# A change to a kernel

A Trainium2 kernel in raw Bass. Each change is traced through the code before it is run; then its result is given, and at the end why.

## The kernel

This version passes the check below. Parts that the changes do not touch are left out, as marked.

~~~python
from collections import defaultdict
from contextlib import ExitStack
import concourse.bass as bass
from concourse import mybir
F32 = mybir.dt.float32
ALU = mybir.AluOpType
ACT = mybir.ActivationFunctionType
AX_X = mybir.AxisListType.X
P = 128
BANK = 512
TAPS = 4
EPS = 1e-5
DMA_RING_BYTES = 1024
N_DECAY = 3
N_DRIVE = 3
N_B_ROW = 2
N_H_T = 3
N_SIDE = 5
N_EW = 3
CHAN_CONV_W, CHAN_CONV_B, CHAN_B_DT, CHAN_D, CHAN_A = 0, 4, 5, 6, 7
class Plan:
    def __init__(self):
        self.slots = defaultdict(list)
        self.at = {}
    def put(self, engine, slot, piece, *index):
        self.slots[engine, slot].append((piece, index))
    def close(self, first, end):
        self.first, self.end = first, end
        for (engine, slot) in self.slots:
            assert first <= slot < end, (engine, slot)
        count = defaultdict(int)
        for engine in ("pe", "dve", "act", "pool", "sp"):
            for slot in range(first, end):
                for piece, index in self.slots[engine, slot]:
                    count[piece] += 1
                    assert (piece, index) not in self.at, (piece, index)
                    self.at[piece, index] = count[piece]
    def nth(self, piece, *index):
        return self.at[piece, index]
    def of(self, engine, slot):
        return self.slots[engine, slot]
    def spread(self, steps, start, end):
        total = sum(cost for cost, _ in steps)
        spent = 0.0
        for cost, pieces in steps:
            slot = start + int(spent * (end - start) / total)
            for lag, engine, piece, *index in pieces:
                self.put(engine, slot + lag, piece, *index)
            spent += cost
class Waiter:
    def __init__(self, engine):
        self.e = engine
        self.known = {}
    def wait_ge(self, sem, value):
        if value > self.known.get(id(sem), 0):
            self.e.wait_ge(sem, value)
            self.known[id(sem)] = value
def norm_steps(kind, index, tiles):
    steps = [(0.7, [(0, "dve", "ln_stats", kind, index, j)]) for j in range(tiles // 2)]
    steps.append((0.7, [(0, "dve", "ln_var", kind, index), (0, "pool", "ln_rstd", kind, index)]))
    steps.append((0.7, []))
    steps += [(0.7, [(0, "dve", "ln_apply", kind, index, j)]) for j in range(tiles // 2)]
    return steps
# ... lines 64 to 103 left out
def mix_steps(b, EC, NH, HC, TB, DC, NX, QB, NB):
# ... lines 105 to 107 left out
    for s in range(NH):
# ... lines 109 to 115 left out
        for c in range(EC):
            j = s * EC + c
            pieces = [(0, "pe", "y_turn", b, s, c), (1, "dve", "y_add", b, s, c), (1, "pool", "gate", b, s, c)]
            if j + 2 < NH * EC:
                pieces.append((1, "sp", "dx_half_load", b, j + 2))
# ... lines 121 to 125 left out
    steps += [(0.7, []), (0.7, [])]
    steps += norm_steps("post", b, TB)
    steps += [(0.7, [(0, "dve", "res_add", b, j)]) for j in range(TB // 2)]
    steps.append((0.3, [(0, "sp", "x1_store", b)]))
    steps += norm_steps("pre", b, TB)
    for c in range(DC):
        for s in range(NH):
            steps.append((0.7, [(0, "pe", "xn2_turn", b, c, s), (1, "act", "xn2_copy", b, c, s)]))
    steps += [(0.7, [])]
    routing = [(1.5, [(0, "pe", "router_mm", b)]),
               (0.5, [(0, "dve", "peak", b), (0, "act", "probs", b)]), (0.7, []),
               (0.5, [(0, "dve", "top1", b)]), (0.5, [(0, "dve", "top2", b)])]
    for q in range(TB // QB):
        routing.append((0.7, [(0, "pe", "mix_turn", b, q), (1, "act", "mix_copy", b, q)]))
    experts = []
    for x in range(NX):
        for g in range(NH):
            for m in range(HC):
                pieces = [(0, "pe", "h1_mm", b, x, g, m), (1, "act", "h1_bias", b, x, g, m)]
                if g == 0 and m == 0:
                    pieces = [(0, "sp", "ew_load", 2 * (b * NX + x) + 1)] + pieces
                if g == NH - 1 and m == HC - 1:
                    pieces.append((1, "sp", "ew_load", 2 * (b * NX + x) + 2))
                if m == HC - 1:
                    pieces.append((1, "act", "gelu", b, x, g))
                experts.append((2.0, pieces))
        for g in range(NH):
            for q in range(QB):
                experts.append((2.0, [(2, "pe", "eo_mm", b, x, g, q), (3, "dve", "eo_add", b, x, g, q)]))
    while routing or experts:
        if routing:
            steps.append(routing.pop(0))
# ... lines 158 to 165 left out
def mamba_moe(nc, x, w_in_t, chan, wx_t, wdt_t, w_out_t, router_w, router_b, w1, b1_t, w2, b2, out):
    NB, L, D = x.shape
    ED = w_out_t.shape[0]
    DTR = wdt_t.shape[1]
    NP = wx_t.shape[2]
    N = (NP - DTR) // 2
    NX = w1.shape[0]
    E = router_w.shape[1]
    H = w1.shape[2]
    NCH = chan.shape[1] // 2
    DC, EC, HC, TB, NH = D // P, ED // P, H // P, L // P, L // BANK
    QB = BANK // P
    assert ED == BANK and H == BANK and L % BANK == 0 and D % P == 0
    PAD = TAPS
    XZW = L + 2 * PAD
    UNITS = N * EC
    NW = 2 * NB
    NU = NW * UNITS
    TILES = N * TB
    plan = Plan()
    slot = 0
    head = prepare_steps(0, EC, NH, DC)
    first = -2 * len(head) - 40
    for i, (_, pieces) in enumerate(head):
        for lag, engine, piece, *index in pieces:
            plan.put(engine, first + 2 * i + lag, piece, *index)
    for w in range(NW):
        for c in range(EC):
            u = 2 * (w * UNITS + c)
            for s in range(NH):
                plan.put("pe", u - 12, "dt_mm", w, c, s)
                plan.put("act", u - 10, "dt_bias", w, c, s)
            plan.put("act", u - 8, "softplus", w, c)
            plan.put("dve", u - 6, "delta", w, c)
            plan.put("pool", u - 6, "u_mul", w, c)
        for n in range(N):
            gn = w * N + n
            plan.put("sp", max(2 * EC * (gn - 1) - 4, -10) if gn else -10, "b_row_load", gn)
        if w + 1 < NW:
            begin = 2 * (w * UNITS + (6 if w % 2 else 2))
            plan.spread(prepare_steps(w + 1, EC, NH, DC), begin, 2 * ((w + 1) * UNITS - 8) - 18)
    for b in range(NB):
        for j in range(TB):
            plan.put("sp", 2 * EC + ((2 * b + 1) * N + N - 1) * TB + j, "y_dump", b, j)
    plan.put("sp", first, "ew_load", 0)
    for b in range(NB - 1):
        begin = 2 * (2 * (b + 1) * UNITS + EC)
        plan.spread(mix_steps(b, EC, NH, HC, TB, DC, NX, QB, NB), begin, begin + 4 * UNITS - 24)
    tail = mix_steps(NB - 1, EC, NH, HC, TB, DC, NX, QB, NB)
    for i, (_, pieces) in enumerate(tail):
# ... lines 216 to 218 left out
    nth = plan.nth
# ... lines 220 to 234 left out
    ctx = ExitStack()
    with ctx:
        def sb(name, shape):
            return ctx.enter_context(nc.sbuf_tensor(name, shape, F32))
        def sem(name):
            return ctx.enter_context(nc.semaphore(name))
        w_in_sb = sb("w_in_sb", [P, DC, 2 * ED])
        wx_sb = sb("wx_sb", [P, 2, EC, NP])
        wdt_sb = sb("wdt_sb", [DTR, 2, ED])
        w_out_sb = sb("w_out_sb", [P, EC, D])
        chan_sb = sb("chan_sb", [P, EC, 2 * NCH])
# ... lines 246 to 250 left out
        b2_sb = sb("b2_sb", [NX, D])
        rank = sb("rank", [P, TB, E])
        minus_half = sb("minus_half", [P, TB])
        expert_w = sb("expert_w", [P, N_EW, DC * H])
        xu = sb("xu", [P, 2, EC, L])
        delta = sb("delta", [P, EC, L])
        h = sb("h", [P, 2, EC, L])
        b_row = sb("b_row", [P, N_B_ROW, L])
        drive = sb("drive", [P, N_DRIVE, L])
        decay = sb("decay", [P, N_DECAY, L])
        y = sb("y", [P, TB, ED])
        xn_t = sb("xn_t", [P, DC, L])
        dbc = sb("dbc", [NP, L])
        c_col = sb("c_col", [P, 2, TB, N])
        xn2_t = sb("xn2_t", [P, DC, L])
        acc = sb("acc", [P, TB, D])
        work = sb("work", [P, 2 * HC * BANK + L])
        prep_work = sb("prep_work", [P, L + XZW])
        norm_scratch = [(sb(f"stats{i}", [P, TB, 6]), sb(f"mv{i}", [P, TB, 2]), sb(f"rstd{i}", [P, TB]))
# ... lines 270 to 273 left out
        cand = sb("cand", [P, TB, E])
        peak = sb("peak", [P, TB])
        mix = sb("mix", [P, TB, NX])
        half = HC * BANK
        prep_half = prep_work[:, 0:L]
        prep_tokens = prep_half.rearrange("p (b d) -> p b d", d=D)
        xz_pad = prep_work[:, L:L + XZW]
        dx_buf = [prep_half, xz_pad[:, PAD:PAD + L]]
        tokens = work[:, 0:TB * D].rearrange("p (b d) -> p b d", b=TB)
        z_half = work[:, 0:half].rearrange("p (c t) -> p c t", c=EC)
        y_half = work[:, half:2 * half].rearrange("p (q e) -> p q e", q=QB)
        dx_half = work[:, 2 * half:2 * half + 2 * BANK].rearrange("p (k t) -> p k t", k=2)
        h1 = work[:, 0:2 * half].rearrange("p (g m t) -> p g m t", g=2, m=HC)
        mix_t = work[0:NX, 2 * half:2 * half + L]
        h_t = [ctx.enter_context(nc.psum_tensor(f"h_t{i}", [P, ED], F32)) for i in range(N_H_T)]
        side = [ctx.enter_context(nc.psum_tensor(f"side{i}", [P, BANK], F32)) for i in range(N_SIDE)]
        b_dram = nc.dram_tensor("b_dram", [2, N, L], F32, kind="Internal").ap()
        xn_dram = nc.dram_tensor("xn_dram", [2, P, DC * L], F32, kind="Internal").ap()
        xz_dram = nc.dram_tensor("xz_dram", [EC, P, L], F32, kind="Internal").ap()
        dx_dram = nc.dram_tensor("dx_dram", [2, EC, P, L], F32, kind="Internal").ap()
        y_dram = nc.dram_tensor("y_dram", [L, ED], F32, kind="Internal").ap()
        x1_dram = nc.dram_tensor("x1_dram", [P, TB * D], F32, kind="Internal").ap()
        done = {piece: sem("s_" + piece) for piece in sorted({p for p, _ in plan.at})
                if piece not in ("b_row_load", "y_dump", "ew_load", "dx_half_load", "dx_load", "dx_store")}
        const_in = sem("const_in")
        pool_set = sem("pool_set")
        ident_set = sem("ident_set")
        neg_a_set = sem("neg_a_set")
        decay_made = sem("decay_made")
        drive_made = sem("drive_made")
        scanned = sem("scanned")
        turned = sem("turned")
        summed = sem("summed")
        soft_step = sem("soft_step")
        var_step = sem("var_step")
        route_step = sem("route_step")
        b_row_in = [sem(f"b_row_in{i}") for i in range(N_B_ROW)]
        y_dumped = [sem(f"y_dumped{i}") for i in range(TB)]
        ew_in = [sem(f"ew_in{i}") for i in range(N_EW)]
        dx_half_in = [sem(f"dx_half_in{i}") for i in range(2)]
        dx_in = [sem(f"dx_in{i}") for i in range(2)]
        dx_out = [sem(f"dx_out{i}") for i in range(2)]
        N_CONST = 11
        consts_there = 16 * N_CONST
        def chan_col(d, c, k):
            return chan_sb[:, c, d * NCH + k:d * NCH + k + 1]
        def norm_io(kind, index):
            if kind == "prep":
                return prep_tokens, prep_tokens, norm_scratch[0]
            return acc, (tokens if kind == "pre" else acc), norm_scratch[1]
        def norm_last(kind, index):
            return nth("ln_apply", kind, index, 1 if kind == "prep" else TB // 2 - 1)
        def pe_program(pe):
            def free_bank(piece, index):
                if (piece, index) in bank_before:
                    reader, its = bank_before[piece, index]
                    pe.wait_ge(done[reader], nth(reader, *its))
                return side[bank_of[piece, index]]
            def turn_tile(i):
                gn, tb = divmod(i, TB)
                pe.wait_ge(ident_set, 2)
                pe.wait_ge(scanned, (gn + 1) * EC)
                if i >= N_H_T:
                    pe.wait_ge(summed, i - N_H_T + 1)
                for c in range(EC):
                    t = pe.e.transpose(h_t[i % N_H_T][:, c * P:(c + 1) * P],
                                       h[:, gn % 2, c, tb * P:(tb + 1) * P], ident[:, :])
                t.then_inc(turned, 1)
            def side_piece(piece, index):
                bank = free_bank(piece, index)
                if piece == "xn_turn":
                    b, s, c = index
                    pe.wait_ge(ident_set, 2)
# ... lines 347 to 419 left out
                elif piece == "eo_mm":
# ... lines 421 to 426 left out
                    for m in range(HC):
                        mm = pe.e.matmul(bank[:, 0:D], h1[:, g, m, q * P:(q + 1) * P], wo[:, m, :],
                                         start=(m == 0), stop=(m == HC - 1 and not with_bias))
                    if with_bias:
                        tb = g * QB + q
                        pe.wait_ge(done["mix_copy"], nth("mix_copy", b, TB // QB - 1))
                        mm = pe.e.matmul(bank[:, 0:D], mix_t[:, tb * P:(tb + 1) * P], b2_sb[:, :],
                                         start=False, stop=True)
                mm.then_inc(done[piece], 1)
            for s in range(plan.first, plan.end):
                i = s - (2 * EC - 2)
                if 0 <= i < NW * TILES:
                    turn_tile(i)
                for piece, index in plan.of("pe", s):
                    side_piece(piece, index)
        def dve_program(dve):
            def scan_unit(k):
                gn, c = divmod(k, EC)
                o, a, v = h[:, gn % 2, c, :], decay[:, k % N_DECAY, :], drive[:, k % N_DRIVE, :]
                if (gn // N) % 2:
                    o, a, v = h[:, gn % 2, c, ::-1], decay[:, k % N_DECAY, ::-1], drive[:, k % N_DRIVE, ::-1]
                dve.wait_ge(decay_made, k + 1)
                dve.wait_ge(drive_made, k + 1)
                if gn >= 2:
                    dve.wait_ge(turned, (gn - 1) * TB)
                dve.e.tensor_tensor_scan(o, a, v, 0.0, ALU.mult, ALU.add).then_inc(scanned, 1)
            def sum_tile(i):
                gn, tb = divmod(i, TB)
                w, n = divmod(gn, N)
                b, d = divmod(w, 2)
                c_n = c_col[:, w % 2, tb, n:n + 1]
                dve.wait_ge(turned, i + 1)
                dve.wait_ge(done["c_copy"], nth("c_copy", w, NH - 1))
                if d == 0 and n == 0:
                    if b:
                        dve.wait_ge(y_dumped[tb], 16 * b)
                    dve.e.tensor_scalar(y[:, tb, :], h_t[i % N_H_T][:, :], c_n, None, ALU.mult).then_inc(summed, 1)
                else:
                    dve.wait_ge(summed, i - TB + 1)
                    dve.e.scalar_tensor_tensor(out=y[:, tb, :], in0=h_t[i % N_H_T][:, :], scalar=c_n,
                                               in1=y[:, tb, :], op0=ALU.mult, op1=ALU.add).then_inc(summed, 1)
            def wide():
                return peak[:, :].rearrange("p (b a) -> p b a", a=1).to_broadcast([P, TB, E])
            steps = [0]
            def ordered(instruction):
                steps[0] += 1
                instruction.then_inc(route_step, 1)
                dve.wait_ge(route_step, steps[0])
            def first_of_largest(p, sel):
                ordered(dve.e.tensor_reduce(peak[:, :], p, AX_X, ALU.max))
                ordered(dve.e.tensor_tensor(cand[:, :, :], p, wide(), ALU.is_equal))
                ordered(dve.e.tensor_tensor(cand[:, :, :], cand[:, :, :], rank[:, :, :], ALU.mult))
                ordered(dve.e.tensor_reduce(peak[:, :], cand[:, :, :], AX_X, ALU.max))
                ordered(dve.e.tensor_tensor(sel, cand[:, :, :], wide(), ALU.is_equal))
            def side_piece(piece, index):
                if piece == "delta":
                    w, c = index
                    dve.wait_ge(done["softplus"], nth("softplus", w, c))
                    op = dve.e.scalar_tensor_tensor(out=delta[:, c, :], in0=delta[:, c, :], scalar=0.0,
                                                    in1=dx_buf[c % 2], op0=ALU.max, op1=ALU.add)
                elif piece == "ln_stats":
                    kind, at, j = index
                    src, dst, (stats, mv, rstd) = norm_io(kind, at)
                    if kind == "prep":
                        dve.wait_ge(done["tok_load"], 16 * nth("tok_load", *at))
                    elif kind == "post":
                        dve.wait_ge(done["out_copy"], nth("out_copy", at, TB - 1))
                    elif kind == "pre":
                        dve.wait_ge(done["res_add"], nth("res_add", at, TB // 2 - 1))
                    else:
                        dve.wait_ge(done["eo_add"], nth("eo_add", at, NX - 1, NH - 1, QB - 1))
                    for tb in (2 * j, 2 * j + 1):
                        op = dve.e.bn_stats(stats[:, tb, :], src[:, tb, :])
                elif piece == "ln_var":
                    kind, at = index
                    src, dst, (stats, mv, rstd) = norm_io(kind, at)
                    n = src.shape[1]
                    dve.wait_ge(done["ln_stats"], nth("ln_stats", kind, at, n // 2 - 1))
                    for tb in range(n):
                        op = dve.e.bn_aggr(mv[:, tb, :], stats[:, tb, :])
                    op.then_inc(var_step, 1)
                    dve.wait_ge(var_step, nth("ln_var", kind, at))
                    op = dve.e.tensor_scalar(rstd[:, 0:n], mv[:, 0:n, 1], EPS, None, ALU.add)
                elif piece == "ln_apply":
                    kind, at, j = index
                    src, dst, (stats, mv, rstd) = norm_io(kind, at)
                    dve.wait_ge(done["ln_rstd"], nth("ln_rstd", kind, at))
                    for tb in (2 * j, 2 * j + 1):
                        op = dve.e.tensor_scalar(dst[:, tb, :], src[:, tb, :], mv[:, tb, 0:1], rstd[:, tb:tb + 1],
# ... lines 516 to 545 left out
                elif piece == "peak":
                    b, = index
                    bank = side[bank_of["router_mm", index]]
                    dve.wait_ge(done["router_mm"], nth("router_mm", b))
                    ordered(dve.e.tensor_tensor(
                        logits[:, :, :], bank[:, 0:TB * E].rearrange("p (b e) -> p b e", b=TB),
# ... lines 552 to 554 left out
                elif piece == "top1":
                    b, = index
                    dve.wait_ge(done["probs"], nth("probs", b))
                    ordered(dve.e.tensor_reduce(peak[:, :], logits[:, :, :], AX_X, ALU.add))
                    ordered(dve.e.reciprocal(peak[:, :], peak[:, :]))
# ... lines 560 to 570 left out
                elif piece == "eo_add":
# ... lines 572 to 575 left out
                    if xp == 0:
                        dve.wait_ge(done["top2"], nth("top2", b))
                        dve.wait_ge(done["x1_store"], 16 * nth("x1_store", b))
                        op = dve.e.tensor_scalar(acc[:, tb, :], bank[:, 0:D], mix[:, tb, 0:1], None, ALU.mult)
                    else:
                        dve.wait_ge(done["eo_add"], nth("eo_add", b, xp - 1, g, q))
                        op = dve.e.scalar_tensor_tensor(out=acc[:, tb, :], in0=bank[:, 0:D],
                                                        scalar=mix[:, tb, xp:xp + 1], in1=acc[:, tb, :],
                                                        op0=ALU.mult, op1=ALU.add)
                elif piece == "fin_add":
                    b, j = index
                    dve.wait_ge(done["ln_apply"], norm_last("fin", b))
                    dve.wait_ge(done["x1_load"], 16 * nth("x1_load", b))
                    op = dve.e.tensor_tensor(acc[:, 2 * j:2 * j + 2, :], acc[:, 2 * j:2 * j + 2, :],
                                             tokens[:, 2 * j:2 * j + 2, :], ALU.add)
                op.then_inc(done[piece], 1)
            dve.wait_ge(const_in, consts_there)
            for s in range(plan.first, plan.end):
                k, odd = divmod(s, 2)
                if not odd and 0 <= k < NU:
                    scan_unit(k)
                i = s - 2 * EC
                if 0 <= i < NW * TILES:
                    sum_tile(i)
                for piece, index in plan.of("dve", s):
                    side_piece(piece, index)
        def act_program(act):
            def feed_decay(k):
                gn, c = divmod(k, EC)
                w, n = divmod(gn, N)
                act.wait_ge(neg_a_set, 3)
                act.wait_ge(done["delta"], nth("delta", w, c))
                if k >= N_DECAY:
                    act.wait_ge(scanned, k - N_DECAY + 1)
                act.e.activation(decay[:, k % N_DECAY, :], delta[:, c, :], ACT.Exp,
                                 scale=neg_a[:, c, w % 2, n:n + 1]).then_inc(decay_made, 1)
            def side_piece(piece, index):
                if piece == "xn_copy":
                    b, s, c = index
                    act.wait_ge(done["xn_turn"], nth("xn_turn", b, s, c))
                    if b >= 2:
                        act.wait_ge(done["z_mm"], nth("z_mm", b - 2, NH - 1, EC - 1))
                    op = act.e.copy(xn_t[:, c, s * BANK:(s + 1) * BANK], side[bank_of["xn_turn", index]][:, :])
                elif piece == "xz_copy":
                    b, c, s = index
                    act.wait_ge(done["proj"], nth("proj", b, c, s))
# ... lines 622 to 624 left out
                    elif b:
                        act.wait_ge(done["delta"], nth("delta", 2 * b - 1, EC - 1))
                    op = act.e.copy(xz_pad[:, PAD + s * BANK:PAD + (s + 1) * BANK], side[bank_of["proj", index]][:, :])
                elif piece == "tap0":
                    w, c = index
                    b, d = divmod(w, 2)
                    at = PAD + (TAPS - 1) * (1 if d else -1)
                    act.wait_ge(const_in, consts_there)
# ... lines 633 to 637 left out
                    if w >= 2:
                        act.wait_ge(drive_made, (w - 1) * UNITS)
                    op = act.e.activation(xu[:, d, c, :], xz_pad[:, at:at + L], ACT.Identity,
                                          scale=chan_col(d, c, CHAN_CONV_W), bias=chan_col(d, c, CHAN_CONV_B))
# ... lines 642 to 646 left out
                elif piece == "dbc_copy":
                    w, s = index
                    act.wait_ge(done["dbc_mm"], nth("dbc_mm", w, s))
                    if w:
                        act.wait_ge(done["dt_mm"], nth("dt_mm", w - 1, EC - 1, NH - 1))
                        act.wait_ge(done["b_store"], 16 * nth("b_store", w - 1))
                        act.wait_ge(done["c_turn"], nth("c_turn", w - 1, NH - 1))
                    op = act.e.copy(dbc[:, s * BANK:(s + 1) * BANK], side[bank_of["dbc_mm", index]][0:NP, :])
                elif piece == "dx_mul":
# ... lines 656 to 658 left out
                    act.wait_ge(done["xn_turn"], nth("xn_turn", b, NH - 1, DC - 1))
                    act.wait_ge(done["xz_store"], 16 * nth("xz_store", b, EC - 1))
                    if c >= 2:
                        act.wait_ge(dx_out[c % 2], 16 * (w * (EC // 2) + c // 2))
                    op = act.e.mul(dx_buf[c % 2], xu[:, 0, c, :], chan_col(0, c, CHAN_D))
                elif piece == "c_copy":
                    w, s = index
                    act.wait_ge(done["c_turn"], nth("c_turn", w, s))
                    if w >= 2:
                        act.wait_ge(summed, (w - 1) * TILES)
                    op = act.e.copy(c_col[:, w % 2, s * QB:(s + 1) * QB, :],
                                    side[bank_of["c_turn", index]][:, 0:QB * NP].rearrange(
                                        "p (q k) -> p q k", q=QB)[:, :, DTR + N:NP])
                elif piece == "dt_bias":
                    w, c, s = index
                    act.wait_ge(done["dt_mm"], nth("dt_mm", w, c, s))
                    if w:
                        act.wait_ge(scanned, (w - 1) * UNITS + (N - 1) * EC + c + 1)
                    op = act.e.activation(delta[:, c, s * BANK:(s + 1) * BANK], side[bank_of["dt_mm", index]][:, :],
                                          ACT.Identity, bias=chan_col(w % 2, c, CHAN_B_DT))
                elif piece == "softplus":
                    w, c = index
                    log_part = dx_buf[c % 2]
                    act.wait_ge(done["dt_bias"], nth("dt_bias", w, c, NH - 1))
                    act.wait_ge(dx_out[c % 2], 16 * (w + 1) * (EC // 2))
                    if c >= 2:
                        act.wait_ge(done["delta"], nth("delta", w, c - 2))
                    done_before = 2 * (nth("softplus", w, c) - 1)
                    act.e.activation(log_part, delta[:, c, :], ACT.Abs).then_inc(soft_step, 1)
                    act.wait_ge(soft_step, done_before + 1)
                    act.e.activation(log_part, log_part, ACT.Exp, scale=-1.0).then_inc(soft_step, 1)
                    act.wait_ge(soft_step, done_before + 2)
                    op = act.e.activation(log_part, log_part, ACT.Ln, bias=1.0)
# ... lines 692 to 716 left out
                elif piece == "probs":
                    b, = index
                    act.wait_ge(done["peak"], nth("peak", b))
                    op = act.e.activation(logits[:, :, :], logits[:, :, :], ACT.Exp)
                elif piece == "mix_copy":
# ... lines 722 to 741 left out
            act.e.preload_act_table_set("natural_log_exp_and_others")
            act.wait_ge(const_in, consts_there)
            for d in range(2):
                k = d * NCH + CHAN_A
                act.e.activation(neg_a[:, :, d, :], chan_sb[:, :, k:k + N], ACT.Exp).then_inc(neg_a_set, 1)
            act.wait_ge(neg_a_set, 2)
            act.e.mul(neg_a[:, :, :, :], neg_a[:, :, :, :], -1.0).then_inc(neg_a_set, 1)
            for s in range(plan.first, plan.end):
                k, odd = divmod(s, 2)
                if not odd and 0 <= k + 2 < NU:
                    feed_decay(k + 2)
                for piece, index in plan.of("act", s):
                    side_piece(piece, index)
        def pool_program(pool):
            def feed_drive(k):
                gn, c = divmod(k, EC)
                w, n = divmod(gn, N)
                pool.wait_ge(done["u_mul"], nth("u_mul", w, c))
                pool.wait_ge(b_row_in[gn % N_B_ROW], 16 * (gn // N_B_ROW + 1))
                if k >= N_DRIVE:
                    pool.wait_ge(scanned, k - N_DRIVE + 1)
                pool.e.tensor_tensor(drive[:, k % N_DRIVE, :], xu[:, w % 2, c, :], b_row[:, gn % N_B_ROW, :],
                                     ALU.mult).then_inc(drive_made, 1)
            def side_piece(piece, index):
                if piece == "u_mul":
                    w, c = index
                    d = w % 2
                    pool.wait_ge(done["delta"], nth("delta", w, c))
                    pool.wait_ge(done["silu_x"], nth("silu_x", w))
                    pool.wait_ge(done["dbc_mm"], nth("dbc_mm", w, NH - 1))
                    if d:
                        pool.wait_ge(done["dx_add"], nth("dx_add", w, c))
                    else:
                        pool.wait_ge(done["dx_mul"], nth("dx_mul", w, c))
                    op = pool.e.tensor_tensor(xu[:, d, c, :], xu[:, d, c, :], delta[:, c, :], ALU.mult)
                elif piece == "ln_rstd":
                    kind, at = index
                    src, dst, (stats, mv, rstd) = norm_io(kind, at)
                    n = src.shape[1]
                    pool.wait_ge(done["ln_var"], nth("ln_var", kind, at))
                    op = pool.e.tensor_tensor(rstd[:, 0:n], rstd[:, 0:n], minus_half[:, 0:n], ALU.pow)
                elif piece == "gate":
                    b, s, c = index
                    j = s * EC + c
                    pool.wait_ge(done["y_add"], nth("y_add", b, s, c))
                    pool.wait_ge(done["z_silu"], nth("z_silu", b, s))
                    op = pool.e.tensor_tensor(z_half[:, c, :], z_half[:, c, :], dx_half[:, j % 2, :], ALU.mult)
                op.then_inc(done[piece], 1)
            pool.e.memset(ident[:, :], 0.0).then_inc(ident_set, 1)
            pool.wait_ge(ident_set, 1)
            pool.e.affine_select(out=ident[:, :], in_=ident[:, :], compare_op=ALU.not_equal, fill=1.0, base=0,
                                 pattern=[[-1, P]], channel_multiplier=1).then_inc(ident_set, 1)
            pool.e.memset(minus_half[:, :], -0.5).then_inc(pool_set, 1)
            for e in range(E):
                pool.e.memset(rank[:, :, e:e + 1], float(E - e)).then_inc(pool_set, 1)
            pool.e.memset(mix[:, :, E:NX], 1.0).then_inc(pool_set, 1)
            pool.e.memset(xz_pad[:, 0:PAD], 0.0).then_inc(pool_set, 1)
            pool.e.memset(xz_pad[:, PAD + L:XZW], 0.0).then_inc(pool_set, 1)
            pool.wait_ge(pool_set, 2 + E + 2)
            for s in range(plan.first, plan.end):
                k, odd = divmod(s, 2)
                if not odd and 0 <= k + 2 < NU:
                    feed_drive(k + 2)
                for piece, index in plan.of("pool", s):
                    side_piece(piece, index)
        def sp_program(sp):
            def load_const(dst, src):
                sp.e.dma_start(dst, src).then_inc(const_in, 16)
            def transfer(piece, index):
                if piece == "tok_load":
                    b, s = index
                    if s:
                        sp.wait_ge(done["xn_turn"], nth("xn_turn", b, 0, DC - 1))
                    elif b:
                        sp.wait_ge(done["delta"], nth("delta", 2 * b - 1, EC - 1))
                    sp.e.dma_start(prep_tokens[:, :, :], x[b, s * BANK:(s + 1) * BANK, :].rearrange(
                        "(b p) d -> p b d", p=P)).then_inc(done["tok_load"], 16)
# ... lines 819 to 824 left out
                elif piece == "xn_load":
                    b, = index
                    last = b == NB - 1
                    sp.wait_ge(done["proj"], nth("proj", NB - 1 if last else b + 1, EC - 1, NH - 1))
                    sp.wait_ge(done["xn_store"], 16 * nth("xn_store", NB - 1 if last else b + 1))
                    if last:
                        sp.wait_ge(done["z_mm"], nth("z_mm", b - 1, NH - 1, EC - 1))
# ... lines 832 to 838 left out
                elif piece == "xz_load":
# ... lines 840 to 843 left out
                    else:
                        sp.wait_ge(done["delta"], nth("delta", 2 * b, EC - 1))
                    sp.e.dma_start(xz_pad[:, PAD:PAD + L], xz_dram[c]).then_inc(done["xz_load"], 16)
                elif piece == "dx_load":
# ... lines 848 to 870 left out
                elif piece == "b_row_load":
                    gn, = index
                    w, n = divmod(gn, N)
                    sp.wait_ge(done["b_store"], 16 * nth("b_store", w))
                    if gn >= N_B_ROW:
                        sp.wait_ge(drive_made, (gn - N_B_ROW + 1) * EC)
                    sp.e.dma_start(b_row[:, gn % N_B_ROW, :], b_dram[w % 2, n:n + 1, :].to_broadcast([P, L])
                                   ).then_inc(b_row_in[gn % N_B_ROW], 16)
                elif piece == "y_dump":
                    b, tb = index
                    sp.wait_ge(summed, (2 * b + 1) * TILES + (N - 1) * TB + tb + 1)
                    if b:
                        sp.wait_ge(done["y_load"], 16 * nth("y_load", b - 1, tb // QB))
                    sp.e.dma_start(y_dram[tb * P:(tb + 1) * P, :], y[:, tb, :]).then_inc(y_dumped[tb], 16)
                elif piece == "y_load":
                    b, s = index
                    for q in range(QB):
                        sp.wait_ge(y_dumped[s * QB + q], 16 * (b + 1))
                    if s:
                        sp.wait_ge(done["y_turn"], nth("y_turn", b, 0, EC - 1))
# ... lines 891 to 894 left out
                elif piece == "dx_half_load":
                    b, j = index
                    s, c = divmod(j, EC)
                    sp.wait_ge(dx_out[c % 2], 16 * ((2 * b + 1) * (EC // 2) + c // 2 + 1))
                    if j >= 2:
# ... lines 900 to 953 left out
            sp.wait_ge(done["xz_store"], 16 * NB * EC)
            sp.wait_ge(done["b_store"], 16 * NW)
            for k in range(2):
                sp.wait_ge(dx_out[k], 16 * NW * (EC // 2))
            for tb in range(TB):
                sp.wait_ge(y_dumped[tb], 16 * NB)
        pe_program(Waiter(nc.tensor))
        dve_program(Waiter(nc.vector))
# ... lines 962 to 964 left out
def kernel(**inputs):
# ... lines 966 to 969 left out
    def chan(s):
        cols = [a["L0_attn_conv_w" + s][:, 0, :], a["L0_attn_conv_b" + s][:, None], a["L0_attn_b_dt" + s][:, None],
                a["L0_attn_Dp" + s][:, None], a["L0_attn_A_log" + s]]
        return np.concatenate(cols, axis=1)
# ... lines 974 to 990 left out
    args = [nc.dram_tensor(k, v.shape, mybir.dt.from_np(v.dtype), kind="ExternalInput").ap() for k, v in arrays.items()]
    out = nc.dram_tensor("out", a["L0_attn_x"].shape, F32, kind="ExternalOutput").ap()
# ... lines 993 to 996 left out
~~~

## The check

Each version is built for the chip and then run in the instruction-level simulator with its race detector on. The run must end, and the outputs must be finite and agree with the reference within bounds. A version can fail by a data race, a semaphore race, a deadlock, NaN or inf, wrong values, a read of memory that it has not written, or a refusal by the build. The simulator fills memory that was never written with NaN and refuses most reads of bytes that still belong to an earlier tile.

## Change 1, to the kernel above

~~~diff
--- before.py
+++ after.py
@@ -11,12 +11,14 @@
 TAPS = 4
 EPS = 1e-5
 DMA_RING_BYTES = 1024
-N_DECAY = 3
+N_DECAY = 2
 N_DRIVE = 3
 N_B_ROW = 2
-N_H_T = 3
-N_SIDE = 5
+N_H_T = 2
+N_SIDE = 2
 N_EW = 3
+N_SCALED = 3
+POOL_TILES = (1, 4, 6)
 CHAN_CONV_W, CHAN_CONV_B, CHAN_B_DT, CHAN_D, CHAN_A = 0, 4, 5, 6, 7
 class Plan:
     def __init__(self):
@@ -257,7 +259,7 @@
         h = sb("h", [P, 2, EC, L])
         b_row = sb("b_row", [P, N_B_ROW, L])
         drive = sb("drive", [P, N_DRIVE, L])
-        decay = sb("decay", [P, N_DECAY, L])
+        scaled = sb("scaled", [P, N_SCALED, ED])
         y = sb("y", [P, TB, ED])
         xn_t = sb("xn_t", [P, DC, L])
         dbc = sb("dbc", [NP, L])
@@ -285,6 +287,7 @@
         dx_half = work[:, 2 * half:2 * half + 2 * BANK].rearrange("p (k t) -> p k t", k=2)
         h1 = work[:, 0:2 * half].rearrange("p (g m t) -> p g m t", g=2, m=HC)
         mix_t = work[0:NX, 2 * half:2 * half + L]
+        decay = [ctx.enter_context(nc.psum_tensor(f"decay{i}", [P, L], F32)) for i in range(N_DECAY)]
         h_t = [ctx.enter_context(nc.psum_tensor(f"h_t{i}", [P, ED], F32)) for i in range(N_H_T)]
         side = [ctx.enter_context(nc.psum_tensor(f"side{i}", [P, BANK], F32)) for i in range(N_SIDE)]
         b_dram = nc.dram_tensor("b_dram", [2, N, L], F32, kind="Internal").ap()
@@ -307,6 +310,8 @@
         soft_step = sem("soft_step")
         var_step = sem("var_step")
         route_step = sem("route_step")
+        tile_scaled = sem("tile_scaled")
+        tile_pooled = sem("tile_pooled")
         b_row_in = [sem(f"b_row_in{i}") for i in range(N_B_ROW)]
         y_dumped = [sem(f"y_dumped{i}") for i in range(TB)]
         ew_in = [sem(f"ew_in{i}") for i in range(N_EW)]
@@ -317,6 +322,13 @@
         consts_there = 16 * N_CONST
         def chan_col(d, c, k):
             return chan_sb[:, c, d * NCH + k:d * NCH + k + 1]
+        def by_pool(i):
+            return i % TB in POOL_TILES
+        def summed_to(i):
+            rounds, tb = divmod(i + 1, TB)
+            return rounds * (TB - len(POOL_TILES)) + tb - sum(t < tb for t in POOL_TILES)
+        def pooled_to(i):
+            return i + 1 - summed_to(i)
         def norm_io(kind, index):
             if kind == "prep":
                 return prep_tokens, prep_tokens, norm_scratch[0]
@@ -334,7 +346,10 @@
                 pe.wait_ge(ident_set, 2)
                 pe.wait_ge(scanned, (gn + 1) * EC)
                 if i >= N_H_T:
-                    pe.wait_ge(summed, i - N_H_T + 1)
+                    if by_pool(i - N_H_T):
+                        pe.wait_ge(tile_scaled, pooled_to(i - N_H_T))
+                    else:
+                        pe.wait_ge(summed, summed_to(i - N_H_T))
                 for c in range(EC):
                     t = pe.e.transpose(h_t[i % N_H_T][:, c * P:(c + 1) * P],
                                        h[:, gn % 2, c, tb * P:(tb + 1) * P], ident[:, :])
@@ -434,7 +449,7 @@
                                          start=False, stop=True)
                 mm.then_inc(done[piece], 1)
             for s in range(plan.first, plan.end):
-                i = s - (2 * EC - 2)
+                i = s - (2 * EC - 1)
                 if 0 <= i < NW * TILES:
                     turn_tile(i)
                 for piece, index in plan.of("pe", s):
@@ -442,9 +457,9 @@
         def dve_program(dve):
             def scan_unit(k):
                 gn, c = divmod(k, EC)
-                o, a, v = h[:, gn % 2, c, :], decay[:, k % N_DECAY, :], drive[:, k % N_DRIVE, :]
+                o, a, v = h[:, gn % 2, c, :], decay[k % N_DECAY][:, :], drive[:, k % N_DRIVE, :]
                 if (gn // N) % 2:
-                    o, a, v = h[:, gn % 2, c, ::-1], decay[:, k % N_DECAY, ::-1], drive[:, k % N_DRIVE, ::-1]
+                    o, a, v = h[:, gn % 2, c, ::-1], decay[k % N_DECAY][:, ::-1], drive[:, k % N_DRIVE, ::-1]
                 dve.wait_ge(decay_made, k + 1)
                 dve.wait_ge(drive_made, k + 1)
                 if gn >= 2:
@@ -462,7 +477,7 @@
                         dve.wait_ge(y_dumped[tb], 16 * b)
                     dve.e.tensor_scalar(y[:, tb, :], h_t[i % N_H_T][:, :], c_n, None, ALU.mult).then_inc(summed, 1)
                 else:
-                    dve.wait_ge(summed, i - TB + 1)
+                    dve.wait_ge(summed, summed_to(i - TB))
                     dve.e.scalar_tensor_tensor(out=y[:, tb, :], in0=h_t[i % N_H_T][:, :], scalar=c_n,
                                                in1=y[:, tb, :], op0=ALU.mult, op1=ALU.add).then_inc(summed, 1)
             def wide():
@@ -595,7 +610,7 @@
                 if not odd and 0 <= k < NU:
                     scan_unit(k)
                 i = s - 2 * EC
-                if 0 <= i < NW * TILES:
+                if 0 <= i < NW * TILES and not by_pool(i):
                     sum_tile(i)
                 for piece, index in plan.of("dve", s):
                     side_piece(piece, index)
@@ -607,8 +622,24 @@
                 act.wait_ge(done["delta"], nth("delta", w, c))
                 if k >= N_DECAY:
                     act.wait_ge(scanned, k - N_DECAY + 1)
-                act.e.activation(decay[:, k % N_DECAY, :], delta[:, c, :], ACT.Exp,
+                act.e.activation(decay[k % N_DECAY][:, :], delta[:, c, :], ACT.Exp,
                                  scale=neg_a[:, c, w % 2, n:n + 1]).then_inc(decay_made, 1)
+            def scale_tile(i):
+                gn, tb = divmod(i, TB)
+                w, n = divmod(gn, N)
+                b, d = divmod(w, 2)
+                at = pooled_to(i) - 1
+                act.wait_ge(turned, i + 1)
+                act.wait_ge(done["c_copy"], nth("c_copy", w, NH - 1))
+                if d == 0 and n == 0:
+                    if b:
+                        act.wait_ge(y_dumped[tb], 16 * b)
+                    into = y[:, tb, :]
+                else:
+                    if at >= N_SCALED:
+                        act.wait_ge(tile_pooled, at - N_SCALED + 1)
+                    into = scaled[:, at % N_SCALED, :]
+                act.e.mul(into, h_t[i % N_H_T][:, :], c_col[:, w % 2, tb, n:n + 1]).then_inc(tile_scaled, 1)
             def side_piece(piece, index):
                 if piece == "xn_copy":
                     b, s, c = index
@@ -665,7 +696,8 @@
                     w, s = index
                     act.wait_ge(done["c_turn"], nth("c_turn", w, s))
                     if w >= 2:
-                        act.wait_ge(summed, (w - 1) * TILES)
+                        act.wait_ge(summed, summed_to((w - 1) * TILES - 1))
+                        act.wait_ge(tile_scaled, pooled_to((w - 1) * TILES - 1))
                     op = act.e.copy(c_col[:, w % 2, s * QB:(s + 1) * QB, :],
                                     side[bank_of["c_turn", index]][:, 0:QB * NP].rearrange(
                                         "p (q k) -> p q k", q=QB)[:, :, DTR + N:NP])
@@ -748,8 +780,11 @@
             act.e.mul(neg_a[:, :, :, :], neg_a[:, :, :, :], -1.0).then_inc(neg_a_set, 1)
             for s in range(plan.first, plan.end):
                 k, odd = divmod(s, 2)
-                if not odd and 0 <= k + 2 < NU:
-                    feed_decay(k + 2)
+                if not odd and 0 <= k + N_DECAY < NU:
+                    feed_decay(k + N_DECAY)
+                i = s - 2 * EC
+                if 0 <= i < NW * TILES and by_pool(i):
+                    scale_tile(i)
                 for piece, index in plan.of("act", s):
                     side_piece(piece, index)
         def pool_program(pool):
@@ -762,6 +797,16 @@
                     pool.wait_ge(scanned, k - N_DRIVE + 1)
                 pool.e.tensor_tensor(drive[:, k % N_DRIVE, :], xu[:, w % 2, c, :], b_row[:, gn % N_B_ROW, :],
                                      ALU.mult).then_inc(drive_made, 1)
+            def pool_tile(i):
+                gn, tb = divmod(i, TB)
+                at = pooled_to(i) - 1
+                pool.wait_ge(tile_scaled, at + 1)
+                if (gn // N) % 2 == 0 and gn % N == 0:
+                    pool.e.nop().then_inc(tile_pooled, 1)
+                else:
+                    pool.wait_ge(tile_pooled, at - len(POOL_TILES) + 1)
+                    pool.e.tensor_tensor(y[:, tb, :], y[:, tb, :], scaled[:, at % N_SCALED, :], ALU.add
+                                         ).then_inc(tile_pooled, 1)
             def side_piece(piece, index):
                 if piece == "u_mul":
                     w, c = index
@@ -802,6 +847,9 @@
                 k, odd = divmod(s, 2)
                 if not odd and 0 <= k + 2 < NU:
                     feed_drive(k + 2)
+                i = s - 2 * EC - 1
+                if 0 <= i < NW * TILES and by_pool(i):
+                    pool_tile(i)
                 for piece, index in plan.of("pool", s):
                     side_piece(piece, index)
         def sp_program(sp):
@@ -878,7 +926,11 @@
                                    ).then_inc(b_row_in[gn % N_B_ROW], 16)
                 elif piece == "y_dump":
                     b, tb = index
-                    sp.wait_ge(summed, (2 * b + 1) * TILES + (N - 1) * TB + tb + 1)
+                    i = (2 * b + 1) * TILES + (N - 1) * TB + tb
+                    if by_pool(i):
+                        sp.wait_ge(tile_pooled, pooled_to(i))
+                    else:
+                        sp.wait_ge(summed, summed_to(i))
                     if b:
                         sp.wait_ge(done["y_load"], 16 * nth("y_load", b - 1, tb // QB))
                     sp.e.dma_start(y_dram[tb * P:(tb + 1) * P, :], y[:, tb, :]).then_inc(y_dumped[tb], 16)
~~~

### Trace

1. Hunks, in order.
   - Constants: `N_DECAY` 3 to 2, `N_H_T` 3 to 2, `N_SIDE` 5 to 2, new `N_SCALED = 3`, `POOL_TILES = (1, 4, 6)`.
   - SBUF: `decay` removed, `scaled` [P, 3, ED] added. PSUM: `decay0/1`, each [P, L].
   - Semaphores `tile_scaled`, `tile_pooled`; helpers `by_pool`, `summed_to`, `pooled_to`.
   - PE: `turn_tile` waits on one of two semaphores; its slot offset goes from 2*EC-2 to 2*EC-1.
   - DVE: scan reads `decay` from PSUM; `sum_tile` skips pool tiles.
   - ACT: `feed_decay` writes PSUM, with look-ahead `N_DECAY`; new `scale_tile`; `c_copy` waits on two counters.
   - Pool: new `pool_tile`, with a `nop` for the first state of a batch. SP: `y_dump` waits on either counter.

2. Shapes. ED = 512 gives EC = 4 and 8 slots per state. Tile 6 exists, and the pacing of one tile per slot (2*EC slots per state) matches TB = 8, so L = 1024 and NH = 2. PSUM: decay 2 x 2 banks, `h_t` 2, `side` 2, total 8 of 8. It fits. SBUF loses 3*4 KiB and gains 3*2 KiB.

3. Operands. The scan has one PSUM input (`decay`) and one SBUF input (`drive`); the Trainium skill allows VectorE one PSUM tensor input. ACT writes fp32 to PSUM, a 4-byte dtype, legal. Pool's new add reads `y` and `scaled`, both SBUF. Each ring entry has its own banks, so ACT writing decay k+2 and DVE scanning k+1 use different banks. Legal.

4. Counters. For i = 0..7: `summed_to(0)=1`, `pooled_to(1)=1`, `summed_to(2)=2`, `pooled_to(4)=2`, `pooled_to(6)=3`, `summed_to(7)=5`. At i = 8, `summed_to` = 6; at i = 9, `pooled_to` = 4. The sum waits `summed_to(i - TB)`, the previous DVE write of that tile. Correct.

5. Ring `scaled`. At at = 3 (i = 9) ACT waits `tile_pooled` >= 1 and writes entry 0; Pool waits `tile_scaled` >= 4 and `tile_pooled` >= 1. The first state writes `y` directly after `y_dumped`, so `y` is never read unwritten. Closed by those waits.

6. Does the `nop` upset `tile_pooled`? In a later batch the `nop` for tile 1 waits only `tile_scaled`. That chain passes `y_dumped[1]`, not the previous adds on tiles 4 and 6. The Trainium skill's PSUM page warns that a `nop` increment may fire while an earlier engine instruction is in flight. With V = 6*N increments owed, `y_dump` of tile 6 waits for V, and an early `nop` could supply one. This is a possible semaphore race, dependent on how the `nop` is ordered; left open.

7. Does ACT, now waiting for PE tiles, close a cycle with the ring? Tile i turns in PE slot i+7, is scaled in ACT slot i+8, pooled in slot i+9. Turn i waits for the reader of i-2, ACT or DVE slot i+6. `feed_decay(k+2)` at slot 2k waits `scanned` k+1, DVE slot 2k. The scan in slot 8*gn waits for the turn in PE slot 8*gn-2. All point backwards or to the same slot's first item. `y_dump` at SP slot i+8 waits Pool slot i+9, and the next batch needs it 8 slots later. No cycle here.

8. Side banks: `N_SIDE` 5 to 2. The map `bank_of` / `bank_before` is left out, but `free_bank` waits for the reader of the previous tenant, and only two banks exist. Which pieces hold a bank longest? `dt_mm` is put at u-12 for s = 0 and 1, and `dt_bias`, its reader, at u-10. With T = u-10, both banks are taken from PE slot T-2 to ACT slot T. (If both shared one bank, the second `dt_mm` would itself wait for ACT slot T.)

9. What does `dt_bias` wait for? `act.wait_ge(scanned, (w - 1) * UNITS + (N - 1) * EC + c + 1)`: unit k = w*UNITS-4+c, scanned in DVE slot 2*w*UNITS-8+2c = T+2. So ACT in slot T waits for a DVE scan two slots ahead. Its decay was fed at ACT slot 2(k-2) = T-2, so ACT alone does not block itself.

10. What must DVE do before that scan? It runs `sum_tile` in slots T and T+1 first, unless the tile is a pool tile. The sum in slot T+1 needs the turn in PE slot T; the sum in slot T needs the turn in PE slot T-1. Tile in slot T+1, modulo 8, for c = 0..3: 7, 1, 3, 5. Tile in slot T: 6, 0, 2, 4. So c = 0, 2, 3 need PE to reach slot T, and c = 1 needs PE slot T-1.

11. Can PE reach slot T? The next `dt_mm` (c+1) sits in slot T after `turn_tile`, so it alone is harmless. Any other side piece in PE slot T-1, or behind the `dt_mm` in T-2, wants a bank and waits for `dt_bias` in ACT slot T. Then: PE waits ACT `dt_bias`; ACT waits DVE's scan in T+2; DVE waits a turn behind the blocked PE piece. That is a cycle. With five banks three others were spare, which is what avoided it.

12. Are there such pieces? `prepare_steps(w+1)` spreads to 2*((w+1)*UNITS-8)-18, ending before the window. `mix_steps(b)` spreads from 4*UNITS+8 to 8*UNITS-16 for b = 0. The boundary w = 3 has its `dt_mm` in slots 6*UNITS-12 to 6*UNITS-6, inside that span. The span needs NB >= 2: `xn_load` looks up `nth("z_mm", b - 1, ...)` for b = NB-1, which would name batch -1 if NB were 1.

13. What is the mix doing there? The window starts at about 47% of the span. The experts are `NX * 16` steps of cost 2.0 with a PE piece each (`h1_mm` or `eo_mm`, HC = 4, QB = 4), against some 65 earlier steps of about 1.0 on average. That midpoint falls among the experts. N is not printed; with N = 16 the span is 232 slots, about 0.6 slot per cost unit, so an expert PE piece comes in nearly every slot.

14. Harmful PE slots from step 10: 6*UNITS-12, -11, -10, -8, -7, -6, -5. With a piece in nearly every slot, several land there. For c = 0, an `h1_mm` in slot 6*UNITS-11 waits for a `dt_bias`, PE never turns tile 7 in slot 6*UNITS-10, DVE never sums it in slot 6*UNITS-9, and the scan in slot 6*UNITS-8 never starts. Exact placement depends on left-out lines of `mix_steps`, but two banks leave no third place under any map.

15. Remaining hunks. `c_copy` waits for both counters through tile (w-1)*TILES-1, the last reader of that `c_col` half; it closes. `y_dump` picks the tile's last writer.

16. Ranking. The side-bank cycle at the middle of batch 0's mix, between direction 2 and 3, does not depend on timing once an expert piece falls in the window. The `nop` race of step 6 is only possible. The forecast is a hang: PE on a side bank, ACT on `scanned`, DVE on `turned`.

Verdict before the run: it deadlocks (chance of passing: 25 in 100).

### Result

The version failed with a semaphore race.

~~~text
SemaphoreRace: Pool (I-37075) increments semaphore 170:tile_pooled from 96 to 97 and is not ordered after SP (I-41701)'s wait for it >= 95, which can be met by Pool (I-37064) (incremented it to 95) and also by this update: on hardware the wait may pass after either.
~~~

## Trying a fix

Step 6 found this fault. SP's wait for 95 is `y_dump` of tile 4 in batch 0; Pool's 96-to-97 update is batch 1's `nop` for tile 1. The `nop` must follow all `at` earlier increments, so it needs a wait for `at`, which keeps the Pool split.

~~~diff
--- before.py
+++ after.py
@@ -803,4 +803,5 @@
                 pool.wait_ge(tile_scaled, at + 1)
                 if (gn // N) % 2 == 0 and gn % N == 0:
+                    pool.wait_ge(tile_pooled, at)
                     pool.e.nop().then_inc(tile_pooled, 1)
                 else:
~~~

Each `nop` now comes after the increments that a wait for 94, 95 or 96 counted, so it cannot meet such a wait early. The awaited adds stand earlier in Pool's own stream, and for `at` = 0 no wait is emitted, so no cycle is added. The serious risk is the deadlock of steps 8 to 14, which lies later, near w = 3, and may have been hidden by the race; it rests on left-out placement. Chance of passing: 56 in 100.

The patched version deadlocked.

~~~text
DeadlockException: Deadlock detected!
simulate(): machine quiescent with 40 timeline(s) still parked — deadlock:
  core 0 I-19377: parked on SemWait { wait: SyncWait { sync_type: semaphore, id: 164, ant_name: Some("turned"), wait_mode: sem_ge_imm, wait_value: Some(368), wait_reg: None }, receive_overhead_ns: 11 }
  core 0 I-2532: parked on DeviceAcquire { device: Engine { engine: PE, component: WAIT_STAGE }, role: OTHER, parts: DeviceParts { mask: 65535, mode: 0 } }
  core 0 I-2532: parked on SemWait { wait: SyncWait { sync_type: semaphore, id: 106, ant_name: Some("s_dt_bias"), wait_mode: sem_ge_imm, wait_value: Some(25), wait_reg: None }, receive_overhead_ns: 29 }
  core 0 I-2533: parked on DeviceAcquire { device: Engine { engine: PE, component: WAIT_STAGE }, role: OTHER, parts: DeviceParts { mask: 65535, mode: 0 } }
[cut]
~~~

### A second try, on top of the first

The first fault is gone; a deadlock that it hid shows, in a message that is cut. I-19377 waits for `turned` 368: tile 367 is summed in DVE slot 375. PE (I-2532) waits for `s_dt_bias` 25, which is 3 * 8 + 1: w = 3, c = 0, s = 0, in ACT slot 374. That piece waits for `scanned` 189, the scan in DVE slot 376, behind the sum, whose turn is behind the PE piece. This is the cycle of steps 9 to 14, set off by `N_SIDE = 2`. The scan wait is too strong: `delta`'s last reader is `feed_decay`, so `decay_made` suffices. A PE piece in slot 372 would still block: `scale_tile(366)` precedes `dt_bias` in ACT slot 374 and needs the turn in PE slot 373. Slot u - 11 removes that too.

~~~diff
--- before.py
+++ after.py
@@ -197,5 +197,5 @@
             for s in range(NH):
                 plan.put("pe", u - 12, "dt_mm", w, c, s)
-                plan.put("act", u - 10, "dt_bias", w, c, s)
+                plan.put("act", u - 11, "dt_bias", w, c, s)
             plan.put("act", u - 8, "softplus", w, c)
             plan.put("dve", u - 6, "delta", w, c)
@@ -706,5 +706,5 @@
                     act.wait_ge(done["dt_mm"], nth("dt_mm", w, c, s))
                     if w:
-                        act.wait_ge(scanned, (w - 1) * UNITS + (N - 1) * EC + c + 1)
+                        act.wait_ge(decay_made, (w - 1) * UNITS + (N - 1) * EC + c + 1)
                     op = act.e.activation(delta[:, c, s * BANK:(s + 1) * BANK], side[bank_of["dt_mm", index]][:, :],
                                           ACT.Identity, bias=chan_col(w % 2, c, CHAN_B_DT))
~~~

The last decay from `delta[:, c, :]` is fed in ACT slot u - 12, so its wait in slot u - 11 looks back. That feed already waited for a scan, through which Pool's older `u_mul` reads are ordered. `scale_tile` in slot u - 11 needs only the turn at the head of PE slot u - 12, before any side piece. PSUM and SBUF totals stay. The left-out bank map may shift, and another tight cycle or race after w = 3 may show. Chance of passing: 68 in 100.

The patched version passed the check.

The last run passes and bears out both cures: the `nop` follows every earlier add, and the side-bank cycle is gone; a chip run was not made. The first try's "it needs a wait for `at`" is too strict: a `nop` ordered after SP's waits would be safe too. Neither `decay_made` nor slot u - 11 was tested alone. The slot of the blocked PE piece is not shown; one in slot 372 rests on left-out placement. "needs only the turn" is false: `scale_tile` also waits for `c_copy` and `tile_pooled`. The split and bank counts stay; the `nop` gives up overlap with earlier adds.

## Why change 1 failed

An increment that a wait did not count is safe if it is ordered after the wait, or after the increments that the wait counted. The message gives the first half. Before the change DVE alone summed the tiles, in one stream, and each `summed` increment sat on the sum itself.

The Trainium skill's PSUM page adds that a `nop`'s increment may fire while earlier engine work is in flight. A chip could dump tile 4 before its last add. How wide the window is was not measured, and no chip run is shown.

The second fault has its own rule: neither the piece that frees a shared bank, nor anything ahead of it in its own stream, may wait for work that stands behind a piece waiting for that bank to be freed. Waiting for the last read of `delta` keeps to it; waiting for the scan that comes after that read did not. Before the change five side banks left others free during that wait.

The trace in hindsight. Step 6 found the place but closed with "left open", and step 16 ranked it as "only possible". Step 6 made the race depend on how the `nop` is ordered and did not settle that order. The check reports an increment ordered neither after a wait that it can meet nor after the increments which that wait counted, and the printed waits of change 1 show neither order. The wait that step 6 named, for tile 6, is exposed in the same way as the one reported. The `nop` comes in the third direction, in slot 266, before the boundary blamed for the hang, and step 16 did not weigh that order.

The hang of steps 8 to 14 was real but came second: it showed once the race was gone, at the boundary w = 3 and c = 0 that step 14 described. The run does not show which PE piece blocked or in which slot, and the printed part of the message has no line for ACT's wait: ACT may have stood at the wait for `scanned` 189 or, with PE blocked in slot 372, at `scale_tile(366)`. Steps 9 to 11 followed the scan alone and passed over `scale_tile`, which can also stand before `dt_bias` on ACT. In the patched version `dt_bias` waits for `decay_made`, which ACT itself has already issued, and stands one slot earlier.

Step 5 is loose: in batch 0 the first write of `y` waits for no `y_dumped`. The counts in step 4 hold.

To carry over. When a `nop` keeps a shared counter in step, trace what orders its increment after every earlier wait that it could meet, or after the increments which that wait counted, per tile; a chain through one tile's `y_dumped` orders nothing for the tiles dumped after it.
